# A change to a kernel

A Trainium2 kernel in raw Bass. Each change is traced through the code before it is run; then its result is given, and at the end why.

## The inputs

The reference program's inputs, by name, type and shape:

~~~text
x: float32 [128, 32, 512]
itok_B_0_23: int32 [128]
itok_B_0_7: int32 [128]
L0_cond_W: float32 [512, 512]
L0_cond_b: float32 [512]
L0_cond_lora_As: float32 [32, 512, 16]
L0_cond_lora_Bs: float32 [32, 16, 512]
L0_ffn_W_gate: float32 [1376, 512]
L0_ffn_W_up: float32 [1376, 512]
L0_ffn_W_down: float32 [512, 1376]
L1_cond_W: float32 [512, 512]
L1_cond_Wr: float32 [8, 512]
L1_cond_A: float32 [8, 16, 512]
L1_cond_B: float32 [8, 512, 16]
L1_ffn_W_base: float32 [512, 512]
L1_ffn_b_base: float32 [512]
L1_ffn_W_router: float32 [8, 512]
L1_ffn_A: float32 [8, 16, 512]
L1_ffn_B: float32 [8, 512, 16]
~~~

## The kernel

This version passes the check below. Parts that the changes do not touch are left out, as marked.

~~~python
import concourse.bass as bass
from concourse import mybir
F32 = mybir.dt.float32
F32R = mybir.dt.float32r
I32 = mybir.dt.int32
ALU = mybir.AluOpType
ACT = mybir.ActivationFunctionType
AXX = mybir.AxisListType.X
P = 128
TOK = 512
LANG_BIAS = 5.0
SCALING = 2.0
DMA = 16
def plain(ap):
    return ap.bitcast(F32)
def build(nc, x, slots, slot_list, langs, w0, b0, a_cols, b_rows, w_gate, w_up, w_down, wb1, rhs2, ra1, b2t, b1, out):
    NT, _, KC, _ = x.shape
# ... lines 18 to 20 left out
    NS = NT // 2
    n_batch = slots.shape[0] * slots.shape[1]
    SEQ = NT * TOK // n_batch
    R = 16
    GB = P // R
    GT = GB * SEQ
    NG = TOK // GT
    E = P // R
    LH = E + E * R
    TC = TOK // P
    n_lang_cols = NT * TC
# ... lines 32 to 132 left out
    res = [res_rows[:, m, :] for m in range(KC)]
    within(cst_region, 5 * ROW)
    c11, c12, c21, c22, c_t3 = (work(n, [TOK], F32) for n in ("c11", "c12", "c21", "c22", "c_t3"))
# ... lines 136 to 210 left out
    b0_sb = work("b0", [KC], F32)
    b1_sb = work("b1", [KC], F32)
# ... lines 213 to 218 left out
    lang_i = work("lang_i", [n_lang_cols], I32)
    lang_f = work("lang_f", [n_lang_cols], F32)
    lang_hot = work("lang_hot", [n_lang_cols, E], F32)
    bank_rows = nc.alloc_psum_tensor("bank", [P, 8, TOK], F32)
    banks = [bank_rows[:, i, :] for i in range(8)]
    acc, ring = banks[:KC], banks[KC:]
    bank_a, bank_y, bank_w, bank_z = (banks[i::4] for i in range(4))
# ... lines 226 to 240 left out
    out_done = [sem(f"out_done{m}") for m in range(KC)]
# ... lines 242 to 245 left out
    slots_in, small_in = sem("slots_in"), sem("small_in")
# ... lines 247 to 253 left out
    x2_stored = {(n, mp): sem(f"x2_stored_{n}_{mp}") for n in ("c11", "c12", "c21", "c22") for mp in range(2)}
# ... lines 255 to 263 left out
    pe_acc, pe_ring = sem("pe_acc"), sem("pe_ring")
# ... lines 265 to 267 left out
    gc21_done, gc22_done = sem("gc21_done"), sem("gc22_done")
# ... lines 269 to 278 left out
    c_closed, l_closed = sem("c_closed"), sem("l_closed")
# ... lines 280 to 315 left out
    for use in ring_order:
# ... lines 317 to 334 left out
    def x_parts(t):
        return [[[0], [1], [2, 3]], [[0], [1], [2], [3]]][t] if t < 2 else [[0, 1], [2, 3]]
# ... lines 337 to 344 left out
    def c_turn(t, m):
        return KC * t + close_order(t).index(m) + 1
    def x_ready(t, k):
        first = next(ks[0] for ks in x_parts(t) if k in ks)
        return x_in[t % 2][first], DMA * len([r for r in range(t % 2, t + 1, 2) for ks in x_parts(r) if ks[0] == first])
# ... lines 350 to 378 left out
    def op_n(s, i, p):
        return (len(D_ORDER) * s + D_ORDER.index(i)) * NP + p
# ... lines 381 to 383 left out
    cop_source = {1: c11, 6: c11, 2: c21, 7: c_t3, 5: c12, 4: c21, 3: c22}
    def c_in(s, q):
        if s > 0:
            return c11, c12, c21, c22
# ... lines 388 to 391 left out
    def cop_n(s, q, i):
        return (2 * s + q) * 7 + C_ORDER.index(i) + 1
# ... lines 394 to 397 left out
    def gate_due(t):
        return {NT - 2: [0, 1, 2], NT - 1: [3, 4, 5, 6]}.get(t, [])
    L_MARKS = [1, 7, 6, 5, 3, "c11", "c21", "c22", "c12"]
    def l_turn(u, mp):
        return 2 * u + mp
    def l_mark(u, mp, what):
        return nth(NT - 1) + len(L_MARKS) * l_turn(u, mp) + L_MARKS.index(what) + 1
    def gate_turn(n):
        return NF * NS + n + 1
    def x2_turn(u, n):
        return DMA * (len([t for t in range(u % 2, NT, 2) for ks in x_parts(t) if ks[0] == n]) + u // 2 + 1)
# ... lines 409 to 412 left out
    def t_split(u, i):
        return 4 * u + t_order(u).index(i) + 1
    S_SPLITS = [3, 1, 2, 4]
    PIECES = 4
# ... lines 417 to 422 left out
    def a_views(t, g, b, at_col):
        n = b.stop - b.start
        return (a_both[:, g, :, at_col:at_col + n * R].rearrange("p k (b r) -> p k b r", b=n),
                a_raw[t % 2][g][:, b, :].rearrange("p b (k r) -> p k b r", k=KC))
# ... lines 427 to 434 stand in the diff
        return "h", t, (g if t < 2 else 0)
    def h_step(t, g=NG - 1):
        return ring_full(*h_use(t, g))
    def h_bank(t, gs):
# ... lines 439 to 442 left out
    def h_tok(gs):
        return slice(gs[0] * GT, (gs[-1] + 1) * GT)
    def g_sums(j):
        return gs_first if j == 0 else gs[j % 2]
    def g_views(n):
# ... lines 448 to 452 left out
        hi, lo = (wring[n % N_W][:, half:half + 2 * P].rearrange("p (q c) -> p q c", q=2) for half in (0, 2 * P))
# ... lines 454 to 479 left out
    def sync_program(e):
        def load_x(t, ks):
            if ks[0] == 0 and t >= 2:
                e.wait_ge(x_lo, x_n(t - 2))
            part = slice(ks[0], ks[-1] + 1)
            e.dma_start(x_raw[t % 2][:, part, :], x[TILE_AT[t]][:, part, :]).then_inc(x_in[t % 2][ks[0]], DMA)
# ... lines 486 to 497 left out
        def load_c(s, q):
# ... lines 499 to 503 left out
            for m in range(KC):
                e.wait_ge(c_stored[m], DMA * c_stores(TILE_AT.index(2 * s + 1) + 1))
            e.dma_start(c11[:, :], c_dram[2 * s, q]).then_inc(cst_in[0], DMA)
            e.dma_start(c12[:, :], c_dram[2 * s + 1, q]).then_inc(cst_in[1], DMA)
# ... lines 508 to 524 left out
        def load_down(g):
            n = pairs_of(g)
            e.dma_start(wd_raw[g][:, 0:n, :, :], w_down[:, 4 * g:4 * g + 2 * n, :].rearrange(
                "p (r k) d -> p r k d", r=n)).then_inc(wd_in[g], DMA)
# ... lines 529 to 543 left out
        def extras(s, pos):
            if pos == slot_at["g", NF - 1, 1] and s + 1 < NS:
                load_c(s + 1, 0)
            if pos == slot_at["d", 1, 0]:
                for mp in range(2):
# ... lines 549 to 555 left out
                    e.dma_start(res[mp][:, :], x[2 * s][:, mp, :]).then_inc(res_in[mp], DMA)
                    e.dma_start(res[2 + mp][:, :], x[2 * s][:, 2 + mp, :]).then_inc(res_in[2 + mp], DMA)
# ... lines 558 to 575 left out
            if pos == N_SLOT - 1:
# ... lines 577 to 580 left out
                for mp in range(2):
                    e.wait_ge(out21_done, 2 * s + mp + 1)
                    e.dma_start(x2_dram[2 * s, 2 + mp], res[2 + mp][:, :]).then_inc(x2_stored["c21", mp], DMA)
# ... lines 584 to 586 left out
                for mp in range(2):
                    e.wait_ge(out11_done, 2 * s + mp + 1)
                    e.dma_start(x2_dram[2 * s, mp], res[mp][:, :]).then_inc(x2_stored["c11", mp], DMA)
                for mp in range(2):
                    e.wait_ge(out12_done, 2 * s + mp + 1)
                    e.dma_start(x2_dram[2 * s + 1, mp], s2[mp][:, :]).then_inc(x2_stored["c12", mp], DMA)
        def load_second(s):
            for mp in range(2):
                e.wait_ge(x2_stored["c12", mp], DMA * (s + 1))
# ... lines 596 to 605 left out
        def load_x2(u, j, h):
            for mp in range(2):
                e.wait_ge(x2_stored[(("c11", "c21"), ("c12", "c22"))[j][h], mp], DMA * (u + 1))
            if u == 0:
                e.wait_ge(op_lo_done, NS * len(op_order))
            elif u == 1:
                e.wait_ge(pe_slot, NS * N_SLOT)
                for mp in range(2):
                    e.wait_ge(x2_stored["c12", mp], DMA * NS)
                e.wait_ge(pair_sum_done, PIECES * (4 * NS - 2))
            else:
                e.wait_ge(pe_acc, l_mark(u - 2, 1, {(0, 0): 1, (0, 1): 5, (1, 0): 5, (1, 1): 3}[j, h]))
# ... lines 618 to 620 left out
        def load_t(u, i):
# ... lines 622 to 626 left out
            else:
                e.wait_ge(pe_acc, l_mark(u - 1, 1, {3: 7, 2: 6, 4: 3}[i]))
            e.dma_start(l_place(u, i)[2], t_dram[u, i - 1].rearrange("k p f -> p k f")).then_inc(t_in[i], DMA)
        def store_out(u, mp):
            n = l_turn(u, mp)
            for r, j, m, ready, value in (
# ... lines 633 to 646 stand in the diff
                    load_x(2, ks)
            if 1 <= t < NT - 3:
                for ks in x_parts(t + 3):
                    load_x(t + 3, ks)
            if t == NT - 3:
                for g in range(2):
                    load_gate_up(g)
            if t == 0:
# ... lines 655 to 662 stand in the diff
                load_gate_up(2)
# ... lines 664 to 669 stand in the diff
            if n % 7 == 6 and n // 7 + 2 < NF:
                load_gate_up(n // 7 + 2)
            if (n - LEAD) % 7 == 6:
                for k in d_late((n - LEAD) // 7):
                    store_down(k)
# ... lines 675 to 687 left out
        for u in range(NS):
# ... lines 689 to 697 left out
                for j, h in ((0, 0), (0, 1), (1, 0)):
                    load_x2(u + 2, j, h)
            if u + 1 < NS:
                load_t(u + 1, 4)
            if u + 2 < NS:
# ... lines 703 to 709 stand in the diff
                col = NG * TILE_AT[t] + g
                if t > 0:
                    e.wait_ge(b_lo_done, NG * (t - 1) + g + 1)
                else:
# ... lines 714 to 718 left out
        def gate_up_sums(j):
# ... lines 720 to 728 left out
            e.tensor_tensor(s1_, a21, a22, ALU.add).then_inc(gs_done, 1)
# ... lines 730 to 733 left out
        def down_sums_late():
# ... lines 735 to 737 left out
            a11, a12, a21, a22 = (wd_late[:, k, half:half + 2 * P] for half in (0, 2 * P) for k in range(2))
            e.wait_ge(ds_done, 4 * g)
            e.tensor_tensor(s1_, a21, a22, ALU.add).then_inc(ds_done, 1)
# ... lines 741 to 762 left out
        def pair_sums(s):
# ... lines 764 to 777 left out
            for done, (out_, in0, in1, op) in enumerate((
                    (t3_sum, b22, b12, ALU.subtract), (t1, b12, b11, ALU.subtract),
                    (t2_sum, t3_sum, b11, ALU.add), (t4, b21, t2_sum, ALU.subtract))):
                if done > 0:
                    e.wait_ge(pair_sum_done, PIECES * (n + done))
                for k in range(2):
                    for h in range(PIECES // 2):
                        cols = slice(h * 2 * TOK // PIECES, (h + 1) * 2 * TOK // PIECES)
                        e.tensor_tensor(out_[:, k, cols], in0[:, k, cols], in1[:, k, cols],
                                        op).then_inc(pair_sum_done, 1)
        slot_regs = [e.alloc_register(f"slot{n}") for n in range(NG * GB)]
        def load_slots(t):
            e.reg_load(slot_regs, slot_sb[0:1, TILE_AT[t] * NG * GB:(TILE_AT[t] + 1) * NG * GB])
        def pick_a(t):
            for g in range(NG):
                if t > 1:
                    e.wait_ge(a_lo_done, a_n(t - 2, g))
                for b in range(GB):
                    slot = e.snap(slot_regs[g * GB + b], min_val=0, max_val=a_table.shape[1] - 1)
                    e.tensor_copy(a_raw[t % 2][g][:, a_place(b), :].unsqueeze(1), a_table[:, bass.ds(slot, 1), :]).then_inc(
                        a_picked, 1)
# ... lines 799 to 807 left out
        e.affine_select(
            out=mask_view, in_=mask_view, compare_op=ALU.is_ge, fill=0.0, base=0,
            pattern=[[-R, GB], [0, SEQ]], channel_multiplier=1).then_inc(pool_const, 1)
        e.wait_ge(pool_const, 5)
        e.affine_select(
            out=mask_view, in_=mask_view, compare_op=ALU.is_ge, fill=0.0, base=R - 1,
            pattern=[[R, GB], [0, SEQ]], channel_multiplier=-1).then_inc(pool_const, 1)
        e.memset(later[:, :, :], 1.0).then_inc(pool_const, 1)
        e.wait_ge(pool_const, 7)
        e.affine_select(
            out=later[:, :, :], in_=later[:, :, :], compare_op=ALU.is_gt, fill=0.0, base=0,
            pattern=[[-1, E], [1, E]], channel_multiplier=0).then_inc(pool_const, 1)
# ... lines 820 to 825 stand in the diff
        pick_a(0)
# ... lines 827 to 846 stand in the diff
                    gate_up_sums(j + 2)
                if s == 0 and j == 1:
                    down_sums_late()
                if s > 0 and j == 1:
# ... lines 851 to 869 left out
        for done, (i, in0, in1, op) in enumerate((
                (3, a11, a21, ALU.subtract), (1, a21, a22, ALU.add), (2, s_raw[1], a11, ALU.subtract),
# ... lines 872 to 877 left out
    def act_program(e):
        def split_x(t, ks=range(KC)):
            for k in ks:
                e.wait_ge(*x_ready(t, k))
                if k == 0 and t >= 2:
                    e.wait_ge(pe_acc, nth(t - 2))
# ... lines 884 to 887 left out
        def turn_a(t, gs=range(NG)):
            for g in gs:
                e.wait_ge(a_picked, GB * (NG * t + g + 1))
                if t > 0:
                    e.wait_ge(pe_ring, h_step(t - 1, g))
                a_to, a_from = a_views(t, g, slice(0, GB), HR)
                e.activation(a_to, a_from, ACT.Copy).then_inc(ab_hi_done, 1)
        def turn_b(t):
            for g in range(NG):
                e.wait_ge(b_in, NG * DMA * (t + 1))
                if t > 1:
                    e.wait_ge(pe_acc, nth(t - 2))
                e.activation(b_hi[t % 2][:, g, :], b_raw[g][:, :], ACT.Copy).then_inc(ab_hi_done, 1)
        def lora_turn(t, gs):
            both = h_bank(t, gs)
            e.wait_ge(pe_ring, h_step(t, gs[-1]))
            if t == 0:
                e.wait_ge(dve_chain, ZEROS + 1)
            else:
                e.wait_ge(*ring_freed(*h_use(t - 1, gs[-1])))
            turned = h_turned[:, gs[0]:gs[-1] + 1, :, :]
            e.activation(turned[0:HR, :, 0, :], both[HR:P, 0::2, 0, :], ACT.Copy).then_inc(h_turned_done, 1)
            e.activation(turned[HR:P, :, 1, :], both[0:HR, 1::2, 0, :], ACT.Copy).then_inc(h_turned_done, 1)
        def lora_hi(t, gs):
            e.wait_ge(*ring_freed(*h_use(t, gs[-1])))
            if t > 1:
                e.wait_ge(pe_acc, nth(t - 2))
            e.activation(lh_hi[t % 2][:, h_tok(gs)], h_masked[:, h_tok(gs)], ACT.Copy).then_inc(lh_hi_done, 1)
        def close_c(t, m):
            e.wait_ge(pe_acc, c_turn(t, m))
            if t not in KEPT and c_stores(t) > 0:
                e.wait_ge(c_stored[m], DMA * c_stores(t))
            e.activation(c_place(t, m)[:, :], c_banks(t)[m][:, :], ACT.Identity, bias=b0_sb[:, m:m + 1]).then_inc(c_closed, 1)
# ... lines 921 to 992 left out
        def begin_z(s, j):
# ... lines 994 to 997 left out
            e.activation(bank_z[b][:, :], bank_y[b][:, :], ACT.Copy).then_inc(yz_done, 1)
# ... lines 999 to 1004 left out
        def silu2(s, j):
# ... lines 1006 to 1009 left out
            if s > 0 and j < 2:
                e.wait_ge(x2_stored["c12", j], DMA * s)
            e.activation(s2[j % 2][:, :], bank_z[j % 2][:, :], ACT.Silu).then_inc(silu2_done, 1)
# ... lines 1013 to 1026 left out
        def down_begin_z(s, mp):
            e.wait_ge(pe_slot, slot_n(s, "d", 6, NP - 1) + 1)
            e.activation(bank_z[mp][:, :], bank_y[mp][:, :], ACT.Copy).then_inc(dyz_done, 1)
# ... lines 1030 to 1053 left out
        def split_x2(u, j, h):
            e.wait_ge(x_in[u % 2][2 * j + h], x2_turn(u, 2 * j + h))
            part = slice(2 * h, 2 * h + 2)
# ... lines 1057 to 1061 left out
        def split_s(i):
            e.wait_ge(s_sum_done, 2 * (S_SPLITS.index(i) + 1))
            e.wait_ge(pe_ring, ring_full("left", KC, 0))
            e.activation(s_hi[i][:, :, :], s_raw[i][:, :, :], ACT.Copy).then_inc(fold_hi_done, 1)
        def route_x(t, cs=range(TC)):
            if t == 0:
                e.wait_ge(pair_sum_done, PIECES * 4 * NS)
                for mp in range(2):
                    e.wait_ge(x2_stored["c12", mp], DMA * NS)
# ... lines 1071 to 1083 left out
        def turn_h(i, t):
            e.wait_ge(pe_ring, ring_full("th", i, t))
            bank = ring_bank("th", i, t)
            u, j = divmod(t, 2)
            if i == 0:
# ... lines 1089 to 1092 left out
                e.activation(hg1t[:, :], bank[:, :], ACT.Copy).then_inc(hg1t_done, 1)
                if u > 1:
                    e.wait_ge(pe_acc, l_mark(u - 2, 1, "c12"))
            elif u > 0:
                e.wait_ge(pe_acc, l_mark(u - 1, 1, "c12"))
            hi = hg1_hi[u % 2][j] if i == 0 else hg2_hi[j]
            e.activation(hi[:, :], bank[:, :], ACT.Copy).then_inc(hgt_hi_done, 1)
        e.dma_start(slot_sb[0:1, :], slot_list).then_inc(slot_list_in, DMA)
        e.dma_start(slot_i[:, :], slots.unsqueeze(1).to_broadcast([GB, R, n_batch // GB])).then_inc(slots_in, DMA)
        for k in range(KC):
            split_x(0, (k,))
# ... lines 1104 to 1126 stand in the diff
        for t in range(1, NT):
            cops = cop_due(t)
            if t > 1:
                lora_turn(t, range(NG))
                if t < NT - 1:
# ... lines 1132 to 1136 left out
                lora_hi(t, range(NG))
                if t < NT - 1:
                    split_x(t + 1, (2, 3))
            if t < NT - 1:
                turn_a(t + 1)
# ... lines 1142 to 1144 left out
            for r, m in enumerate(close_order(t)):
# ... lines 1146 to 1150 left out
                if t < NT - 1:
                    for n in gate_due(t)[r:r + 1]:
                        gate_up_hi(n)
            if t < NT - 1:
                turn_b(t + 1)
            if t == NT - 2:
                for n in gate_due(t + 1):
# ... lines 1158 to 1207 left out
        def begin_y_l(u, mp):
            n = l_turn(u, mp)
            e.wait_ge(pe_acc, l_mark(u, mp, 1))
            if n == 0:
                e.wait_ge(out21_done, 2 * NS)
            else:
                e.wait_ge(gc21_done, gate_turn(n - 1))
            e.activation(bank_y[0][:, :], bank_a[0][:, :], ACT.Copy).then_inc(ay_done, 1)
        def copy_7_l(u, mp):
            n = l_turn(u, mp)
            e.wait_ge(pe_acc, l_mark(u, mp, 7))
            if n == 0:
                e.wait_ge(pair_sum_done, PIECES * 4 * NS)
                for half in range(2):
                    e.wait_ge(x2_stored["c11", half], DMA * NS)
                    e.wait_ge(x2_stored["c21", half], DMA * NS)
            else:
                e.wait_ge(out_done[2], DMA * n)
            e.activation(res[2][:, :], bank_w[0][:, :], ACT.Identity,
                         bias=b1_sb[:, 2 + mp:3 + mp]).then_inc(p7s_done, 1)
        def begin_z_l(u, mp):
            n = l_turn(u, mp)
            e.wait_ge(pe_acc, l_mark(u, mp, 6))
            if n == 0:
                e.wait_ge(out12_done, 2 * NS)
            else:
                e.wait_ge(l_closed, 2 * n)
            e.activation(bank_z[0][:, :], bank_y[0][:, :], ACT.Copy).then_inc(yz_done, 1)
        def copy_z(u, mp):
            n = l_turn(u, mp)
            e.wait_ge(pe_acc, l_mark(u, mp, 5))
            if n > 0:
                e.wait_ge(out_done[3], DMA * n)
            e.activation(res[3][:, :], bank_z[0][:, :], ACT.Identity,
                         bias=b1_sb[:, 2 + mp:3 + mp]).then_inc(vz_done, 1)
        def close_l(u, mp, what):
            n = l_turn(u, mp)
            r, bank = {"c11": (0, bank_a[0]), "c12": (1, bank_z[0])}[what]
# ... lines 1246 to 1252 stand in the diff
        weight_product(1)
        split_x2(0, 1, 0)
        weight_product(2)
        split_x2(0, 1, 1)
# ... lines 1257 to 1270 left out
        for u in range(NS):
# ... lines 1272 to 1304 left out
            close_l(u, 0, "c12")
# ... lines 1306 to 1318 left out
                if u + 2 == NS:
                    router(1, a + 2)
                turn_h(0, b + 2)
            close_l(u, 1, "c11")
# ... lines 1323 to 1328 stand in the diff
            links[0] += 1
            return op.then_inc(dve_chain, 1)
        def split_x(t, ks=range(KC)):
            for k in ks:
# ... lines 1333 to 1339 left out
        def turn_a(t, gs=range(NG)):
            for g in gs:
                e.wait_ge(ab_hi_done, ab_hi_n(t, "a", g))
                for b, at_col, hi_col in ((slice(0, HB), 0, HR), (slice(HB, GB), P + HR, P)):
                    a_to, a_from = a_views(t, g, b, at_col)
                    a_high, _ = a_views(t, g, b, hi_col)
                    done = e.tensor_tensor(a_to, a_from, plain(a_high), ALU.subtract)
                done.then_inc(a_lo_done, 1)
        def turn_b(t):
            for g in range(NG):
                e.wait_ge(ab_hi_done, ab_hi_n(t, "b", g))
                e.tensor_tensor(b_lo[t % 2][:, g, :], b_raw[g][:, :], plain(b_hi[t % 2][:, g, :]),
                                ALU.subtract).then_inc(b_lo_done, 1)
        def lora_in(t, gs):
            both = h_bank(t, gs)
            mine = h_masked[:, h_tok(gs)]
            turned = h_turned[:, gs[0]:gs[-1] + 1, :, :].rearrange("p g w c -> p (g w) c")
            e.wait_ge(h_turned_done, 2 * h_step(t, gs[-1]))
            e.wait_ge(pe_ring, h_step(t, gs[-1]))
            if (t, gs[0]) == (0, 0):
                e.wait_ge(pool_const, MASK)
                e.wait_ge(w0_lo_done, KC)
            if t > 0:
                e.wait_ge(lh_lo_done, h_step(t - 1, gs[-1]))
            linked(e.tensor_tensor(by_turn(mine), both[:, :, 0, :], turned, ALU.add))
            e.wait_ge(dve_chain, links[0])
            linked(e.tensor_tensor(by_turn(mine), both[:, :, 1, :], by_turn(mine), ALU.add))
            e.wait_ge(dve_chain, links[0])
            by_group = mine.rearrange("p (g c) -> p g c", c=GT)
            e.scalar_tensor_tensor(out=by_group, in0=by_group, scalar=SCALING,
                                   in1=own_batch[:, :].unsqueeze(1).to_broadcast([P, len(gs), GT]),
                                   op0=ALU.mult, op1=ALU.mult).then_inc(dve_freed, 1)
# ... lines 1372 to 1375 left out
        def gate_up_sums(j):
# ... lines 1377 to 1382 left out
            e.tensor_tensor(s1_, a21, a22, ALU.add).then_inc(gs_done, 1)
# ... lines 1384 to 1387 left out
        def gate_up_lo(n):
            e.wait_ge(g_hi_done, n + 1)
            hi, lo, src = g_views(n)
            e.tensor_tensor(lo, src, plain(hi), ALU.subtract).then_inc(g_lo_done, 1)
# ... lines 1392 to 1395 left out
        def cop_begin(s, q):
# ... lines 1397 to 1407 left out
            e.tensor_tensor(c12[:, :], in12[:, :], in11[:, :], ALU.subtract).then_inc(c_t1_done, 1)
        def cop_rest(s, q, i):
# ... lines 1410 to 1420 left out
            if i == 1:
                e.wait_ge(c_t1_done, n + 1)
                e.wait_ge(cop_lo_done, cop_n(s, q, 1))
                e.tensor_tensor(c11[:, :], in22[:, :], c12[:, :], ALU.subtract).then_inc(c_t2_done, 1)
# ... lines 1425 to 1453 left out
        def sum_c22(s, j):
# ... lines 1455 to 1459 left out
            e.tensor_tensor(v[b][:, :], bank_z[b][:, :], p7s[b][:, :], ALU.add).then_inc(gc22_done, 1)
        def sum_c21(s, j):
            b = j % 2
            e.wait_ge(pe_slot, slot_n(s, "g", j, 4) + 1)
            e.tensor_tensor(p7s[b][:, :], bank_y[b][:, :], p7s[b][:, :], ALU.add).then_inc(gc21_done, 1)
        def product_1(s, j):
# ... lines 1466 to 1472 left out
            e.tensor_tensor(dst[:, :], s1[b][:, :], p7s[b][:, :], ALU.mult).then_inc(h1_done, 1)
        def product_2(s, j):
            b, n = j % 2, NF * s + j
            e.wait_ge(silu2_done, n + 1)
            e.wait_ge(gc22_done, n + 1)
            dst = s2[0] if j == NF - 1 else (h12, h22)[j % 2][j // 2]
            e.tensor_tensor(dst[:, :], s2[b][:, :], v[b][:, :], ALU.mult).then_inc(h2_done, 1)
        def down_7_residual(s, mp):
            e.wait_ge(pe_slot, slot_n(s, "d", 7, NP - 1) + 1)
            e.wait_ge(res_in[2 + mp], DMA * (s + 1))
            e.tensor_tensor(res[2 + mp][:, :], bank_w[mp][:, :], res[2 + mp][:, :], ALU.add).then_inc(dp7x_done, 1)
        def down_z22(s, mp):
            e.wait_ge(pe_slot, slot_n(s, "d", 5, NP - 1) + 1)
            e.wait_ge(dp7s_done, 2 * s + 2)
            e.tensor_tensor(v[mp][:, :], bank_z[mp][:, :], v[mp][:, :], ALU.add).then_inc(dz22_done, 1)
        def out21(s, mp):
            e.wait_ge(pe_slot, slot_n(s, "s", 1, 0) + 1)
            e.wait_ge(dp7x_done, 2 * s + mp + 1)
            e.tensor_tensor(res[2 + mp][:, :], bank_y[mp][:, :], res[2 + mp][:, :], ALU.add).then_inc(out21_done, 1)
        def out22(s, mp):
            e.wait_ge(pe_slot, slot_n(s, "s", 1, 0) + 1)
            e.wait_ge(dz22_done, 2 * s + mp + 1)
            e.tensor_tensor(v[mp][:, :], bank_w[mp][:, :], v[mp][:, :], ALU.add).then_inc(out22_done, 1)
        def out11(s, mp):
            e.wait_ge(pe_slot, slot_n(s, "s", 0, 0) + 1)
            e.wait_ge(res_in[mp], DMA * (s + 1))
            e.tensor_tensor(res[mp][:, :], bank_a[mp][:, :], res[mp][:, :], ALU.add).then_inc(out11_done, 1)
        def out12(s, mp):
            e.wait_ge(pe_slot, slot_n(s, "d", 3, NP - 1) + 1)
            e.wait_ge(x_second_in[mp], 2 * DMA * (s + 1))
            e.tensor_tensor(s2[mp][:, :], bank_z[mp][:, :], s2[mp][:, :], ALU.add).then_inc(out12_done, 1)
# ... lines 1504 to 1512 left out
        def split_s(i):
            e.wait_ge(fold_hi_done, len(fold_parts) + S_SPLITS.index(i) + 1)
            e.tensor_tensor(s_lo[i][:, :, :], s_raw[i][:, :, :], plain(s_hi[i][:, :, :]),
                            ALU.subtract).then_inc(fold_lo_done, 1)
        def sum_c21_l(u, mp):
            n = l_turn(u, mp)
            e.wait_ge(pe_acc, l_mark(u, mp, "c21"))
            e.wait_ge(p7s_done, gate_turn(n))
            e.tensor_tensor(res[2][:, :], bank_y[0][:, :], res[2][:, :], ALU.add).then_inc(gc21_done, 1)
        def sum_c22_l(u, mp):
            n = l_turn(u, mp)
            e.wait_ge(pe_acc, l_mark(u, mp, "c22"))
            e.wait_ge(vz_done, n + 1)
            e.tensor_tensor(res[3][:, :], bank_w[0][:, :], res[3][:, :], ALU.add).then_inc(gc22_done, 1)
        def fold_rest(which, i):
            e.wait_ge(fold_hi_done, fold_parts.index((which, i)) + 1)
            first, hi, lo = fold_views(which, i)
            e.tensor_tensor(lo, first, plain(hi), ALU.subtract).then_inc(fold_lo_done, 1)
        def weight_product(i):
            if i < KC:
# ... lines 1533 to 1537 left out
                e.tensor_tensor(own, own, ident[:, :], ALU.add).then_inc(m2_eye_done, 1)
# ... lines 1539 to 1548 left out
        def over(ap):
            return ap[:, :].unsqueeze(2).to_broadcast([P, TC, E])
        def router(i, t):
# ... lines 1552 to 1557 left out
            if i == 0:
                linked(e.scalar_tensor_tensor(
                    out=logit[:, :, :], in0=lang_hot[:, TC * t:TC * t + TC, :], scalar=LANG_BIAS,
                    in1=mine[:, :, 0:E], op0=ALU.mult, op1=ALU.add))
# ... lines 1562 to 1572 left out
            else:
                e.wait_ge(expo_done, router_turn[i, t])
                linked(e.tensor_reduce(z_sum[:, :], expo[:, :, :], AXX, ALU.add))
# ... lines 1576 to 1578 left out
                linked(e.tensor_tensor(prob[:, :, :], expo[:, :, :], over(z_inv), ALU.mult))
                e.wait_ge(dve_chain, links[0])
                keys, weight = prob[:, :, :], prob[:, :, :]
            other = keys.unsqueeze(2).to_broadcast([P, TC, E, E])
            own = keys.unsqueeze(3).to_broadcast([P, TC, E, E])
            linked(e.tensor_tensor(greater[:, :, :, :], other, own, ALU.is_gt))
            e.wait_ge(dve_chain, links[0])
            linked(e.scalar_tensor_tensor(
                out=wins[:, :, :, :], in0=greater[:, :, :, :], scalar=-0.5,
                in1=later[:, :, :].unsqueeze(1).to_broadcast([P, TC, E, E]), op0=ALU.add, op1=ALU.mult))
# ... lines 1589 to 1592 left out
            linked(e.tensor_reduce(rank[:, :, :], greater[:, :, :, :], AXX, ALU.add))
            e.wait_ge(dve_chain, links[0])
            e.wait_ge(expo_done, router_turn[i, t])
            e.scalar_tensor_tensor(out=picked[:, :, :], in0=rank[:, :, :], scalar=1.5 - (E - 1) / 2, in1=weight,
                                   op0=ALU.is_lt, op1=ALU.mult).then_inc(picked_done, 1)
            e.wait_ge(picked_done, router_turn[i, t])
            linked(e.tensor_reduce(p_sum[:, :], picked[:, :, :], AXX, ALU.add))
# ... lines 1600 to 1602 left out
            linked(e.scalar_tensor_tensor(out=gate[:, :, :], in0=picked[:, :, :], scalar=SCALING,
                                          in1=over(p_inv), op0=ALU.mult, op1=ALU.mult))
# ... lines 1605 to 1609 left out
            e.tensor_tensor(
                hg[i][t % 2][:, :, :, :], mine[:, :, E:LH].rearrange("p c (e r) -> p c e r", e=E),
                gate[:, :, :].unsqueeze(3).to_broadcast([P, TC, E, R]), ALU.mult).then_inc(hg_done[i], 1)
# ... lines 1613 to 1619 left out
        def route_h(t):
            for half in range(2):
                e.wait_ge(pe_ring, ring_full("rh", t, half))
                part = lx[t % 4][:, 2 * half:2 * half + 2, LH:2 * LH]
                e.tensor_tensor(part, part, ring_bank("rh", t, half)[:, 0:2 * LH].rearrange("p (c n) -> p c n", c=2),
                                ALU.add).then_inc(dve_freed, 1)
# ... lines 1626 to 1633 left out
        for k in range(KC):
            split_x(0, (k,))
            split_w0(k)
            split_x(1, (k,))
            if k == 0:
                e.wait_ge(slots_in, DMA)
# ... lines 1640 to 1654 stand in the diff
        lora_rest(1, (1,))
        split_x(2, (1, 2, 3))
        for t in range(1, NT):
            cops = cop_due(t)
            if t > 1:
                for i in {2: (3,), 3: (1, 2, 3, 4)}.get(t, ()):
                    down_sum(t - 2, i)
# ... lines 1662 to 1667 stand in the diff
            if t < NT - 1:
                turn_a(t + 1)
            if t == 2:
                down_sum(0, 4)
            for q, i in cops[:2]:
# ... lines 1673 to 1676 left out
            for r in range(KC):
# ... lines 1678 to 1684 left out
                    cop_rest(0, q, i)
                if t < NT - 1:
                    for n in gate_due(t)[r:r + 1]:
                        gate_up_lo(n)
            if t < NT - 1:
# ... lines 1690 to 1697 stand in the diff
            gate_up_lo(n)
        e.wait_ge(small_in, 3 * DMA)
        e.wait_ge(pool_const, EXPERT)
        linked(e.tensor_copy(lang_f[:, :], lang_i[:, :]))
        linked(e.tensor_copy(expert_f[:, :], expert_i[:, :]))
        e.wait_ge(dve_chain, links[0])
        linked(e.tensor_tensor(lang_hot[:, :, :], lang_f[:, :].unsqueeze(2).to_broadcast([P, n_lang_cols, E]),
                               expert_f[:, :].unsqueeze(1).to_broadcast([P, n_lang_cols, E]), ALU.is_equal))
        def make(s, j, ks):
            for k in ks:
                if s == 0 and LEAD + 7 * j + k < N_G:
                    gate_up_lo(LEAD + 7 * j + k)
# ... lines 1710 to 1779 left out
        for u in range(NS):
# ... lines 1781 to 1811 left out
            sum_c22_l(u, 1)
            if more:
                if u + 2 == NS:
                    turn_h(0, b + 2)
# ... lines 1816 to 1821 stand in the diff
        def mm3(out_ap, w_hi, w_lo, v_hi, v_lo, start, stop):
            mm(out_ap, w_hi, v_hi, start, False)
            mm(out_ap, w_hi, v_lo, False, False)
            return mm(out_ap, w_lo, v_hi, False, stop)
# ... lines 1826 to 1834 left out
        def take_h(t, g):
            if t < 2:
                if (t, g) != (0, 0):
                    e.wait_ge(*ring_freed("h", *divmod(NG * t + g - 1, NG)))
# ... lines 1839 to 1847 left out
        def lora_in(t, gs):
            for g in gs:
                bank = take_h(t, g)
                e.wait_ge(a_lo_done, a_n(t, g))
                for w in range(2):
                    at_tok = g * GT + w * GT // 2
                    first = P if w == 0 else 0
                    for k in range(KC):
                        if g == 0 and w == 0:
                            e.wait_ge(x_lo, x_n(t, k))
                        done = mm(by_turn(bank[:, w * GT:(w + 1) * GT]), a_both[:, g, k, first:first + P],
                                  xa[t % 2][:, :, k, at_tok:at_tok + GT // 2], k == 0, k == KC - 1)
            done.then_inc(pe_ring, 1)
# ... lines 1861 to 1863 left out
        def cond_lora(t, m, g):
            s = t % 2
            tok = slice(g * GT, (g + 1) * GT)
            done = mm3(c_banks(t)[m][:, tok], b_hi[s][:, g, m * P:(m + 1) * P], b_lo[s][:, g, m * P:(m + 1) * P],
                       lh_hi[s][:, tok], lh_lo[s][:, tok], False, g == NG - 1)
            if g == NG - 1:
                done.then_inc(pe_acc, 1)
# ... lines 1871 to 1876 left out
        BANK_OF = {1: bank_a, 2: bank_a, 7: bank_w, 6: bank_y, 4: bank_y, 5: bank_z, 3: bank_z}
        def gate_up(s, j, i):
            b, n = j % 2, NF * s + j
            bank = BANK_OF[i][b]
# ... lines 1881 to 1896 left out
            if i == 3:
                e.wait_ge(gc22_done, n + 1)
# ... lines 1899 to 1901 left out
            if s == 0 and j == 1 and i == 1:
                for marked in (bank_y[1], bank_z[1]):
                    mm(marked[:, :], wt[:, 0:P], cop_hi[i][:, 0, :], True, True)
            for q in range(2):
                done = mm3(bank[:, :], wt[:, q * P:(q + 1) * P], wt[:, (2 + q) * P:(3 + q) * P],
                           cop_hi[i][:, q, :], cop_lo[i][:, q, :], q == 0 and i in (1, 7), q == 1)
            done.then_inc(pe_slot, 1)
        def down(s, i, p):
            n = op_n(s, i, p)
            bank = BANK_OF[i]
            wt = take_slot(slot_n(s, "d", i, p))
            e.wait_ge(op_lo_done, n + 1)
            for mp in (1, 0):
# ... lines 1915 to 1923 left out
                done = mm3(bank[mp][:, :], wt[:, mp * P:(mp + 1) * P], wt[:, (2 + mp) * P:(3 + mp) * P],
                           op_hi[n % N_OP][:, :], op_lo[n % N_OP][:, :], p == 0 and i in (1, 7), p == NP - 1)
            done.then_inc(pe_slot, 1)
        def down_single(s, half):
            wt = take_slot(slot_n(s, "s", half, 0))
            e.wait_ge(h10_lo_done, 2 * s + 2)
            if half == 1:
# ... lines 1931 to 1933 left out
            for mp in range(2):
                w_hi, w_lo = wt[:, mp * P:(mp + 1) * P], wt[:, (2 + mp) * P:(3 + mp) * P]
                first, second = (bank_a, bank_z) if half == 0 else (bank_y, bank_w)
# ... lines 1937 to 1949 left out
        def route_x(t):
# ... lines 1951 to 1956 left out
            for c in range(TC):
                bank = take_ring("rx", t, c)
# ... lines 1959 to 1963 left out
        def turn_h(i, t):
            bank = take_ring("th", i, t)
# ... lines 1966 to 1972 left out
        def route_h(t):
# ... lines 1974 to 1976 left out
            for half in range(2):
                bank = take_ring("rh", t, half)
# ... lines 1979 to 1982 left out
        def out_product(u, mp, i):
            n = l_turn(u, mp)
            bank = BANK_OF[i][0]
            hi, lo = m2_hi, m2_lo
            rows, cols = {1: 0, 2: 2, 4: 2}.get(i, 0), slice(mp * P, (mp + 1) * P)
            if i == 1:
# ... lines 1989 to 1991 left out
                else:
                    e.wait_ge(l_closed, 2 * n - 1)
            if i == 7:
                if n == 0:
                    e.wait_ge(out22_done, 2 * NS)
                else:
                    e.wait_ge(gc22_done, gate_turn(n - 1))
            if i == 6:
                e.wait_ge(ay_done, gate_turn(n))
            if i in (4, 5):
                e.wait_ge(yz_done, gate_turn(n))
# ... lines 2003 to 2013 left out
            if i in S_OF:
                e.wait_ge(fold_lo_done, len(fold_parts) + S_SPLITS.index(S_OF[i]) + 1)
                hi, lo = s_hi[S_OF[i]], s_lo[S_OF[i]]
            if i == 4:
                cols = slice((2 + mp) * P, (3 + mp) * P)
# ... lines 2019 to 2021 left out
            if i in L_MARKS:
                done.then_inc(pe_acc, 1)
        CLOSING = {"c11": (bank_a, 0, 0), "c21": (bank_y, 0, 2), "c22": (bank_w, 1, 2), "c12": (bank_z, 1, 0)}
        def out_h1(u, mp, what):
            bank, j, half = CLOSING[what]
            if what == "c22":
                e.wait_ge(p7s_done, gate_turn(l_turn(u, mp)))
            e.wait_ge(*ring_freed("th", 0, 2 * u + j))
            cols = slice((half + mp) * P, (half + mp + 1) * P)
            mm3(bank[0][:, :], m2_hi[:, KC, cols], m2_lo[:, KC, cols],
                hg1_hi[u % 2][j][:, :], hg1_lo[u % 2][j][:, :], False, False)
        def out_h2(u, mp, what):
            bank, j, half = CLOSING[what]
# ... lines 2035 to 2037 left out
            cols = slice((half + mp) * P, (half + mp + 1) * P)
            mm3(bank[0][:, :], b2_hi[:, cols], b2_lo[:, cols], hg2_hi[j][:, :], hg2_lo[j][:, :],
                False, True).then_inc(pe_acc, 1)
# ... lines 2041 to 2043 left out
        for k in range(KC):
            for t, ms in ((0, range(KC)), (1, range(KC - 1))):
                if k == 3:
                    lora_in(0, (t,))
                bank, hi, lo = c_banks(t), xa_hi[t], xa_lo[t]
# ... lines 2049 to 2060 left out
        def lora_out_half(t, g):
            e.wait_ge(lh_lo_done, h_step(t, g))
            e.wait_ge(b_lo_done, NG * (t + 1))
# ... lines 2064 to 2076 left out
        for t in range(2, NT):
# ... lines 2078 to 2091 left out
            e.wait_ge(b_lo_done, NG * (t + 1))
# ... lines 2093 to 2176 left out
    B, S, D = x.shape
# ... lines 2178 to 2209 left out
~~~

## The check

Each version is built for the chip and then run in the instruction-level simulator with its race detector on. The run must end, and the outputs must be finite and agree with the reference within bounds. A version can fail by a data race, a semaphore race, a deadlock, NaN or inf, wrong values, a read of memory that it has not written, or a refusal by the build. The simulator fills memory that was never written with NaN and refuses most reads of bytes that still belong to an earlier tile. The race detector takes semaphore waits and drains, with what follows from them, as order. Queue order serves between TensorE's matmuls and transposes, except in the row-tile case below; on another engine it does not order a compute instruction's write after an earlier compute instruction's read, whatever the distance. It also counts as data races, when nothing orders them, two engines on one PSUM bank and 32-partition quadrant, reads included; two matmuls from different row tiles of one tiling mode into one bank and quadrant; and two Pool instructions in which different Q7 cores both read or both write the same 16 partitions, the cores being counted from each operand's start partition. A wait on an engine's compute instruction covers its earlier compute instructions. Most reads of SBUF or PSUM bytes last written under another tensor's name are refused, padding included.

## Change 1, to the kernel above

~~~diff
--- before.py
+++ after.py
@@ -427,8 +427,7 @@
     def a_place(b):
         return (b + HB) % GB
     def ab_hi_n(t, what, g):
-        order = "a0", "b0", "b1", "a1"
-        return 2 * NG * t + (order if t == 1 else sorted(order)).index(f"{what}{g}") + 1
+        return 2 * NG * t + ("a0", "a1", "b0", "b1").index(f"{what}{g}") + 1
     def a_n(t, g=NG - 1):
         return NG * t + g + 1
     def h_use(t, g):
@@ -633,14 +632,17 @@
                     (0, 0, mp, l_closed, 2 * n + 1), (2, 0, 2 + mp, gc21_done, gate_turn(n)),
                     (3, 1, 2 + mp, gc22_done, gate_turn(n)), (1, 1, mp, l_closed, 2 * n + 2)):
                 e.wait_ge(ready, value)
-                e.dma_start(out[2 * u + j, m], res[r][:, :]).then_inc(out_done[r], DMA)
+                cols = slice(0, TOK // 2 if (n, r) == (2 * NS - 1, 1) else TOK)
+                e.dma_start(out[2 * u + j, m][:, cols], res[r][:, cols]).then_inc(out_done[r], DMA)
         for ks in x_parts(0):
             load_x(0, ks)
             part = slice(ks[0], ks[-1] + 1)
             e.dma_start(w0_raw[:, part, :], w0[:, part, :]).then_inc(w0_in[ks[0]], DMA)
-            load_x(1, ks[:1])
+            if ks[0] < 2:
+                load_x(1, ks)
         e.dma_start(a_table[:, :, :], a_cols).then_inc(a_table_in, DMA)
-        load_x(1, [KC - 1])
+        for ks in x_parts(1)[2:]:
+            load_x(1, ks)
         for t in range(NT):
             if t == 0:
                 for ks in x_parts(2):
@@ -655,8 +657,8 @@
                 e.wait_ge(b_in, NG * DMA * 2)
                 for ks in x_parts(3):
                     load_x(3, ks)
-            if t < 2:
-                load_down(t)
+            if t == 0:
+                load_down(0)
             if t == NT - 1:
                 for n in range(7):
                     store_gate_up(n)
@@ -664,6 +666,8 @@
             for m in range(KC):
                 for n in d_due(t, m):
                     store_down(n)
+            if t == 1:
+                load_down(1)
         load_down_late()
         for n in range(7, N_G):
             store_gate_up(n)
@@ -703,7 +707,7 @@
                 load_x2(u + 2, 1, 1)
             store_out(u, 1)
         for m in range(KC):
-            e.wait_ge(out_done[m], DMA * 2 * NS)
+            e.wait_ge(out_done[m], DMA * (2 * NS + (1 if m == 1 else 0)))
     def pool_program(e):
         def gather(t):
             for g in range(NG):
@@ -820,6 +824,10 @@
         e.iota(expert_i[:, :], [[1, E]], base=0, channel_multiplier=0).then_inc(pool_const, 1)
         e.wait_ge(slot_list_in, DMA)
         load_slots(0)
+        e.dma_start(b0_sb[:, :], b0).then_inc(small_in, DMA)
+        e.dma_start(b1_sb[:, :], b1).then_inc(small_in, DMA)
+        lang_rows = langs.unsqueeze(1).to_broadcast([P // SEQ, SEQ, n_lang_cols])
+        e.dma_start(lang_i[:, :], lang_rows).then_inc(small_in, DMA)
         e.wait_ge(w0_in[2], DMA)
         gather(0)
         e.wait_ge(a_table_in, DMA)
@@ -827,20 +835,18 @@
         load_slots(1)
         pick_a(1)
         gather(1)
-        e.dma_start(b0_sb[:, :], b0).then_inc(small_in, DMA)
-        e.dma_start(b1_sb[:, :], b1).then_inc(small_in, DMA)
-        lang_rows = langs.unsqueeze(1).to_broadcast([P // SEQ, SEQ, n_lang_cols])
-        e.dma_start(lang_i[:, :], lang_rows).then_inc(small_in, DMA)
+        load_slots(2)
+        pick_a(2)
         for t in range(NT):
-            if t + 2 < NT:
-                load_slots(t + 2)
-                pick_a(t + 2)
             for m in close_order(t):
                 if t not in KEPT:
                     e.wait_ge(c_closed, c_turn(t, m))
                     e.dma_start(c_dram[TILE_AT[t], m], c_out[m][:, :]).then_inc(c_stored[m], DMA)
             if t + 2 < NT:
                 gather(t + 2)
+            if t + 3 < NT:
+                load_slots(t + 3)
+                pick_a(t + 3)
         for s in range(NS):
             for j in range(NF):
                 if s == 0 and j + 2 < NF:
@@ -1104,23 +1110,23 @@
             split_w0(k)
             split_x(1, (k,))
         turn_a(0)
+        lora_turn(0, (0,))
         turn_b(0)
-        lora_turn(0, (0,))
         lora_hi(0, (0,))
         lora_turn(0, (1,))
         turn_a(1, (0,))
         lora_hi(0, (1,))
-        turn_b(1)
         lora_turn(1, (0,))
+        turn_a(1, (1,))
         e.wait_ge(small_in, 3 * DMA)
         e.wait_ge(w0_lo_done, KC)
         close_c(0, 0)
-        turn_a(1, (1,))
         close_c(0, 1)
+        turn_b(1)
         lora_hi(1, (0,))
+        lora_turn(1, (1,))
         close_c(0, 2)
         close_c(0, 3)
-        lora_turn(1, (1,))
         split_x(2, (0, 1))
         lora_hi(1, (1,))
         split_x(2, (2, 3))
@@ -1246,7 +1252,8 @@
             e.wait_ge(pe_acc, l_mark(u, mp, what))
             if n > 0:
                 e.wait_ge(out_done[r], DMA * n)
-            e.activation(res[r][:, :], bank[:, :], ACT.Identity, bias=b1_sb[:, mp:mp + 1]).then_inc(l_closed, 1)
+            cols = slice(0, TOK // 2 if (n, what) == (2 * NS - 1, "c12") else TOK)
+            e.activation(res[r][:, cols], bank[:, cols], ACT.Identity, bias=b1_sb[:, mp:mp + 1]).then_inc(l_closed, 1)
         split_x2(0, 0, 0)
         weight_product(0)
         split_x2(0, 0, 1)
@@ -1323,6 +1330,9 @@
             close_l(u, 1, "c12")
             if more:
                 split_t(u + 1, 4)
+        e.wait_ge(gc22_done, gate_turn(2 * NS))
+        half = slice(TOK // 2, TOK)
+        e.dma_start(out[NT - 1, 1][:, half], res[1][:, half]).then_inc(out_done[1], DMA)
     def dve_program(e):
         links = [0]
         def linked(op):
@@ -1640,15 +1650,15 @@
                 linked(e.tensor_scalar(row_i[:, :], slot_i[:, :], float(R), r_f[:, 0:1], ALU.mult, ALU.add))
                 assert links[0] == ROWS
         turn_a(0)
+        lora_in(0, (0,))
         turn_b(0)
-        lora_in(0, (0,))
         lora_rest(0, (0,))
         lora_in(0, (1,))
         turn_a(1, (0,))
         lora_rest(0, (1,))
-        turn_b(1)
         lora_in(1, (0,))
         turn_a(1, (1,))
+        turn_b(1)
         lora_rest(1, (0,))
         lora_in(1, (1,))
         split_x(2, (0,))
@@ -1662,6 +1672,9 @@
                 lora_in(t, range(NG))
                 if t < NT - 1:
                     split_x(t + 1, (0,))
+                else:
+                    for n in gate_due(t)[:2]:
+                        gate_up_lo(n)
                 lora_rest(t, range(NG))
                 if t < NT - 1:
                     split_x(t + 1, (1, 2, 3))
@@ -1690,8 +1703,8 @@
                 turn_b(t + 1)
             if t == NT - 3:
                 gate_up_sums(0)
-            if t == NT - 2:
-                for n in gate_due(t + 1):
+            if t == NT - 1:
+                for n in gate_due(t)[2:]:
                     gate_up_lo(n)
                 gate_up_sums(1)
         for n in range(7, LEAD):
@@ -1816,6 +1829,10 @@
                     split_t(u + 1, 1)
                 split_t(u + 1, 4)
                 route_h(b + 2)
+        half = slice(TOK // 2, TOK)
+        e.wait_ge(pe_acc, l_mark(NS - 1, 1, "c12"))
+        e.wait_ge(out_done[1], DMA * (2 * NS - 1))
+        e.tensor_scalar(res[1][:, half], bank_z[0][:, half], 1.0, b1_sb[:, 1:2], ALU.mult, ALU.add).then_inc(gc22_done, 1)
     def pe_program(e):
         def mm(out_ap, lhs, rhs, start, stop):
             return e.matmul(out_ap, lhs, rhs, start=start, stop=stop, skip_group_check=True)
~~~

### Trace

1. The hunks, in order.
- `ab_hi_n`: one fixed order a0, a1, b0, b1 for every t.
- `store_out`: the store for (n, r) == (2*NS-1, 1) covers columns 0:256 only.
- sync preamble: x tile 1 parts [2] and [3] load after `a_table`.
- sync loop: `load_down(1)` moves to the end of t = 1.
- final sync wait: `out_done[1]` must reach DMA*(2*NS+1).
- Pool: three `small_in` DMAs move before `gather(0)`; `pick_a` is re-indexed.
- ACT preamble: `lora_turn(0,(0,))`, `turn_a(1,(1,))`, `turn_b(1)` and `lora_turn(1,(1,))` move.
- ACT `close_l`: the last c12 covers columns 0:256. The ACT tail adds a DMA of `res[1]` columns 256:512.
- DVE preamble: `turn_b(0)` and `turn_b(1)` move later.
- DVE loop: `gate_up_lo(3..6)` and `gate_up_sums(1)` move to t = NT-1.
- DVE tail: a new `tensor_scalar` from `bank_z[0]` into `res[1]`, incrementing `gc22_done`.

2. `ab_hi_n`. ACT order for t = 0 is `turn_a(0)` (a0, a1), then `turn_b(0)` (b0, b1), counts 1 to 4. For t = 1 it is `turn_a(1,(0,))`, `turn_a(1,(1,))`, `turn_b(1)`. With NG = 2 the counts are 5, 6, 7, 8, and the formula gives 4+1 to 4+4. For t > 1, `sorted(order)` already gave a0, a1, b0, b1. The counts agree.

3. Does the ACT/DVE preamble order close a cycle? DVE now runs `lora_in(1,(0,))`, `turn_a(1,(1,))`, `turn_b(1)`, `lora_rest(1,(0,))`. DVE `turn_b(1)` waits for ACT's b0, which follows `close_c(0, 1)`. That needs `pe_acc` at 2, so tile 0's LoRA product, which rests on `lora_rest(0,(1,))` and the first `turn_b(0)`, both earlier on DVE. If PE first runs `lora_in(1,(1,))`, it asks for DVE's `lora_in(1,(0,))` and `a_lo_done`, also before `turn_b(1)`. Tile 1's `lora_out_half` already needed `lora_hi(1,(0,))`, which stood after `close_c(0, 1)` before the change too. ACT's `lora_turn(1,(1,))` needs `pe_ring` from `lora_in(1,(1,))` and DVE's freeing of (0,1). No printed wait makes either depend on `close_c(0, 2)`. PE lines 2049 to 2060 and 2064 to 2076 are left out; the printed lines show no cycle.

4. Moving `lora_turn(0,(0,))` ahead of `turn_b(0)`: it waits for `dve_chain` at ZEROS + 1 and `pe_ring`. PE's `lora_in(0,(0,))` itself waits only for `a_lo_done` from `turn_a(0)` and x. DVE's matching `lora_in(0,(0,))` moved the same way, and `turn_b` adds no `linked` operation, so chain counts stay.

5. Sync x loads. `x_parts(1)` is [[0],[1],[2],[3]]. The loop over `x_parts(0)` issues [0] at ks[0] = 0 and [1] at ks[0] = 1, and none at 2. The tail issues [2] and [3]. Each of the four `x_in[1][k]` receives one 16, and `w0_in[2]` still rises in the third trip, which serves Pool's wait.

6. `load_down(1)`. Its body has no wait, only the DMA into `wd_raw[1]`. Could a store at t = 1 need it first? `down_sum(t - 2, i)` runs at t = 2 and 3, so group 1's sums belong to t = 3. `d_due` is left out; the printed lines give no such need.

7. Pool. Old order: pick(1), gather(1), small DMAs, then pick(2) at the head of trip 0 and pick(3) at the head of trip 1. New order: pick(2) before the loop, pick(3) at the tail of trip 0. These are the same places in the stream, the last being pick(NT-1) at the tail of trip NT-4. `small_in` still collects 3*16, and its readers wait for the full 48. What else uses those bytes early is not printed.

8. `gate_up_lo` at NT-1. `gate_due(NT-1)` is [3,4,5,6]; [:2] gives 3 and 4 and [2:] gives 5 and 6, so `g_lo_done` keeps its order. ACT issues the four `gate_up_hi` at the end of t = NT-2, ahead of `lora_turn(NT-1)`, so DVE's new waits are met. Sync's `store_gate_up(5)` and `(6)` at NT-1 now wait until DVE leaves its r loop, and any `store_down` for `d_due(NT-1, m)` would queue behind them. Would DVE in that loop need such a store? Lines 1678 to 1684 and `d_due` are left out, so this remains a possibility and carries no finding.

9. Last output, counters. n = 2*NS-1. `sum_c22_l(NS-1, 1)` brings `gc22_done` to `gate_turn(2*NS-1)`, and the added operation brings it to `gate_turn(2*NS)`, which the ACT tail awaits. `out_done[1]` gets 2*NS sync stores and one ACT store, matching the final wait. The halves of `res[1]` are disjoint; ACT awaits DMA*n and DVE awaits DMA*(2*NS-1), the same number, so the earlier store has finished reading. SBUF `res[1]` and DRAM are clean. The new operation has one PSUM input, fp32 output in SBUF and a [P,1] fp32 scalar, which is legal.

10. Last output, PSUM. Who else touches bank 3 (`bank_z[0]`) then? ACT runs `e.wait_ge(pe_acc, l_mark(u, mp, "c12"))`, `out_done[1]` at DMA*n, then `e.activation(res[r][:, cols], bank[:, cols], ...)` with bank = `bank_z[0]`, columns 0:256, all 128 partitions. DVE runs `e.wait_ge(pe_acc, l_mark(NS - 1, 1, "c12"))`, `e.wait_ge(out_done[1], DMA * (2 * NS - 1))`, then reads `bank_z[0][:, half]`, columns 256:512, the same 128 partitions.
Both are released by the same PE mark. Columns 0:512 of fp32 are one 2 KiB bank, so the halves share bank 3 in all four quadrants.

11. Is one read ordered after the other by some further wait? DVE waits on no `l_closed` at its tail; the value of `out_done[1]` it awaits belongs to the store of n = 2*NS-2, whose ACT close is the previous one. ACT waits on `gc22_done` only after its c12 read, before the DMA. Its own wait for `out_done[1]` is equally old. The preceding DVE `sum_c22_l` lies before the new read and gives no edge from ACT's c12. So nothing orders the two reads. The Trainium skill's PSUM page states that two engines on one bank and quadrant at once collide, ScalarE read against VectorE read included, even at disjoint columns. The check counts reads as well.

12. Weighing. The unordered ACT and DVE reads of bank 3 stand on printed lines and hold on every schedule, since no semaphore path joins them. The possible store queue stall of step 8 would be met earlier but rests on unseen lines. Forecast: the race detector will report a PSUM bank conflict on `bank_z[0]` at the last c12.

Verdict before the run: it fails with a data race (chance of passing: 5 in 100).

### Result

The version failed with a data race.

~~~text
PsumBankConflict: PSUM bank conflict (core 0): DVE READ(bank) and the earlier Activation READ(bank) both use PSUM bank 3, partitions 0-31, and nothing orders them: the earlier instruction is Activation instruction #876 and engine DVE is only synchronized with Activation instructions through #874.
Prior Instruction I-5960 : ACT Activation wait:S[out_done1]>=112 out=[dt.float32@res_192_set+512:[[2048, 128], [1, 256]]] in=[dt.float32@bank_set+1536:[[4096, 128], [1, 256]], dt.float32@b1_294_set+1:[[4, 128], [1, 1]], 1, 0] func=ActivationFunctionType.Identity  update:S[l_closed]++1
Current Instruction I-8334 : DVE TensorScalarPtr wait:S[out_done1]>=112 out=[dt.float32@res_192_set+768:[[2048, 128], [1, 256]]] in=[dt.float32@bank_set+1792:[[4096, 128], [1, 256]], 1, dt.float32@b1_294_set+1:[[4, 128], [1, 1]]] op0=AluOpType.mult reverse0=False op1=AluOpType.add reverse1=False apply_transpose=False is_tensor_scalar_addr=False is_scalar_tensor_tensor=False is_tensor_tensor_scan=False negate_second_output=False  update:S[gc22_done]++1
~~~

## Trying a fix

Steps 10 and 11 found it: Activation #876 (I-5960, bank_set+1536) is the final c12 read, and DVE I-8334 (+1792) shares bank 3; both wait for out_done1 at 112 = 16 * 7. DVE, synchronized only through #874, must await l_closed at 4 * NS; no similar printed read needs mending.

~~~diff
--- before.py
+++ after.py
@@ -1833,4 +1833,5 @@
         e.wait_ge(pe_acc, l_mark(NS - 1, 1, "c12"))
         e.wait_ge(out_done[1], DMA * (2 * NS - 1))
+        e.wait_ge(l_closed, 4 * NS)
         e.tensor_scalar(res[1][:, half], bank_z[0][:, half], 1.0, b1_sb[:, 1:2], ALU.mult, ALU.add).then_inc(gc22_done, 1)
     def pe_program(e):
~~~

Each of the 2 * NS turns closes c11 and c12, so l_closed reaches 4 * NS exactly when the final ACT c12 completes. DVE then reads bank 3 after it. ACT awaits gc22_done only afterwards, so no cycle forms, and all counts stay. The split store remains. A second fault hidden behind this report is possible, but the message stood near the program's end, which makes one less likely. Chance of passing: 88 in 100.

The patched version passed the check.

The pass confirms that a wait for `l_closed` at `4 * NS` orders the two reads, and shows no second fault that the check finds; the patched version was not run on a chip. The patch cures the fault and keeps the split store. It gives up the overlap of the two closing reads, which one shared bank cannot allow. The DVE tail's waits for `pe_acc` and `out_done[1]` are now implied by the new one, yet harmless.

## Why change 1 failed

The rule is in the message and in the PSUM page of the Trainium skill: two engines on one bank and quadrant at the same time collide, reads and disjoint columns included, and colliding reads mostly return wrong data. Before the change one ACT activation read the whole bank, so no second reader had to be ordered. A chip would be harmed whenever the two reads overlap, which the shared mark makes likely (not run).

The trace in hindsight. The forecast was right, and by the true cause. Steps 10 and 11 decided it, and both hold. Recounted with NS = 4, the two waits of step 9 are both 112, and the total for `out_done[1]` is 16·9 = 144; the patch leaves both as they were. Steps 3, 6, 7 and 8 rested partly on left-out lines. The patched version keeps the preamble, `load_down(1)`, Pool and `gate_up_lo` moves and passes, so the stall left open in step 8 causes no deadlock, and the need left open in step 6 does not show in the check.

To carry over. When a closing read of a PSUM tile is split by columns between ScalarE and VectorE, check whether both halves lie in one 2 KiB bank and whether a wait orders the two reads; disjoint columns and a shared release mark order nothing.
